# A change to a kernel

A Trainium2 kernel in raw Bass. Each change is traced through the code before it is run; then its result is given, and at the end why.

## The inputs

From the reference program:

~~~python
kernel_name = 'mk_recurrent_d1_jaxref_r8_b64d6f'
~~~

The reference program's inputs, by name, type and shape:

~~~text
L0_attn_hidden_states: float32 [4, 512, 256]
L0_attn_W_qkv: float32 [256, 8192]
L0_attn_W_z: float32 [256, 4096]
L0_attn_W_b: float32 [256, 32]
L0_attn_W_a: float32 [256, 32]
L0_attn_conv_w: float32 [8192, 4]
L0_attn_dt_bias: float32 [32]
L0_attn_A_log: float32 [32]
L0_attn_norm_w: float32 [128]
L0_attn_W_out: float32 [4096, 256]
L0_ffn_W_router: float32 [8, 256]
L0_ffn_W_sgate: float32 [1, 256]
L0_ffn_Ws_gate_up: float32 [256, 1408]
L0_ffn_Ws_down: float32 [704, 256]
L0_ffn_We_gate_up: float32 [8, 256, 352]
L0_ffn_We_down: float32 [8, 176, 256]
~~~

## The kernel

This version passes the check below. Parts that the changes do not touch are left out, as marked.

~~~python
from contextlib import ExitStack
import numpy as np
import concourse.bass as bass
from concourse import mybir
F32 = mybir.dt.float32
BF16 = mybir.dt.bfloat16
ALU = mybir.AluOpType
# ... lines 8 to 13 stand in the diff
REP = NV // NK
C = 128
NC_ = T // C
TILES = BATCH * NC_
U = REP * NC_
STEPS = NK * BATCH
UNITS = STEPS * U
E, I_MOE, I_SH = 8, 176, 704
F = E * I_MOE + I_SH
FT = -(-F // P)
# ... lines 24 to 43 left out
def prepare_block(nc, x, small_w, decay_rows, keep, g_rows, comb_rows):
    cst, xnT, prep = keep["cst"], keep["xnT"], keep["prep"]
    with ExitStack() as ctx:
# ... lines 47 to 90 left out
        xn_ready, xnt_ps, xt_ready, xt_kept = sem("xn_ready"), sem("xnT_ps"), sem("xt_ready"), sem("xnT_kept")
        small_ps, small_out = sem("small_ps"), sem("small_out")
# ... lines 93 to 98 left out
        def _(sp):
            for b in range(BATCH):
# ... lines 101 to 115 left out
        def _(dve):
# ... lines 117 to 121 left out
            dve.wait_ge(loaded, BATCH * 16)
# ... lines 123 to 130 left out
            link(nc.vector.tensor_scalar(diff[:, :], diff[:, :], 0.25, LN_EPS, ALU.mult, ALU.add))
            link(nc.vector.memset(expo[:, :], -0.5))
            nc.vector.scalar_tensor_tensor(var[:, :], var[:, :], 1.0 / D, diff[:, :],
                                           ALU.mult, ALU.add).then_inc(var_ready, 1)
            dve.wait_ge(pow_done, 1)
            a_bv = a_b[:, :].rearrange("p (h b v c) -> p h b v c", h=NK, b=BATCH, v=REP)
            a_av = a_a[:, :].rearrange("p (h b v c) -> p h b v c", h=NK, b=BATCH, v=REP)
# ... lines 138 to 148 stand in the diff
                                          ps_s[k][:, NV:2 * NV].rearrange("p (h o v) -> p h o v", v=REP, o=1)).then_inc(small_out, 1)
                    nc.vector.tensor_copy(routed[:, bass.ds(b * NC_ + c, 1), :],
                                          ps_s[k][:, 2 * NV:NSMALL]).then_inc(small_out, 1)
            dve.wait_ge(small_out, 4 * TILES)
            dve.wait_ge(w_loaded, 64)
            nc.vector.tensor_tensor(a_a[:, :], a_a[:, :], dtb[:, :], ALU.add).then_inc(u_ready, 1)
            link(nc.vector.tensor_reduce(top[:, :], routed[:, :, 0:E], AX.X, ALU.max))
# ... lines 156 to 192 left out
            nc.vector.tensor_tensor(sum_g[:, :], sum_hi[:, :], sum_lo[:, :], ALU.add).then_inc(sumg_ready, 1)
            dve.wait_ge(gam_ready, 1)
            link(nc.vector.tensor_scalar(prep[:, :, NGAM * U:(NGAM + 1) * U], prep[:, :, GAM * U:(GAM + 1) * U],
                                         -1.0, None, ALU.mult))
        @block.gpsimd
        def _(pool):
            pool.wait_ge(var_ready, 1)
# ... lines 200 to 210 stand in the diff
            act.wait_ge(small_out, 4 * TILES)
            act.wait_ge(w_loaded, 64)
            def units(ap):
                return ap.rearrange("p (s u) -> p s u", u=U)
            nc.scalar.activation(prep[:, :, BETA * U:(BETA + 1) * U], units(a_b[:, :]), ACT.Sigmoid).then_inc(act_s, 1)
            nc.scalar.activation(comb[:, :, E:E + 1], routed[:, :, E:E + 1], ACT.Sigmoid).then_inc(sg_ready, 1)
            act.wait_ge(u_ready, 1)
# ... lines 218 to 231 left out
            for k in range(4):
                nc.scalar.activation(rows[:, k, :], ps_t[k % 2][:, :], ACT.Copy,
                                     scale=1.0 if k < 2 else -1.0).then_inc(rows_out, 1)
            act.wait_ge(comb_ps, 1)
            nc.scalar.activation(combT[:, 0, :], ps_s[0][:, 0:P], ACT.Copy).then_inc(comb_out, 1)
            rest = TILES * (E + 1) - P
            nc.scalar.activation(combT[0:rest, 1, :], ps_s[1][0:rest, 0:P], ACT.Copy).then_inc(comb_out, 1)
# ... lines 239 to 250 stand in the diff
                    pe.wait_ge(xt_ready, b * NC_ + c + 1)
                    pe.wait_ge(small_out, TILES + 3 * (b * NC_ + max(c - 1, 0)))
                    for m in range(KT):
                        last = nc.tensor.matmul(ps_s[k][:, 0:NSMALL], xt[:, k, m * P:(m + 1) * P], ws[:, m, :],
                                                start=(m == 0), stop=(m == KT - 1))
                    last.then_inc(small_ps, 1)
            pe.wait_ge(g_ready, 1)
# ... lines 258 to 270 left out
def ffn_block(nc, wg_dram, wu_dram, wd_dram, keep, comb_rows):
    xnT, gate = keep["xnT"], keep["gate"]
    spans = []
    for j in range(FT):
# ... lines 275 to 280 left out
    GROUPS = ((0, 1), (1, 4), (4, 9), (9, FT))
    comb_v = comb_rows.rearrange("(t e) c -> t e c", e=E + 1)
    with ExitStack() as ctx:
# ... lines 284 to 287 left out
        wg = sb("wg", [P, KT, FT * P])
        wu = sb("wu", [P, KT, FT * P])
        wd = sb("wd", [P, FT, D])
        hid = sb("hid", [P, FT, T])
        scale = sb("scale", [P, FT, T])
# ... lines 293 to 297 left out
        g_ps, u_ps, silu_done, prod_done, hid_done = sem("g_ps"), sem("u_ps"), sem("silu_done"), sem("prod_done"), sem("hid_done")
        o_ps, gate_done = sem("o_ps"), sem("gate_done")
        block = ctx.enter_context(nc.Block())
        @block.sync
        def _(sp):
            for k, (j0, j1) in enumerate(GROUPS):
                cols = slice(j0 * P, j1 * P)
                sp.dma_start(wg[:, :, cols], wg_dram[:, :, cols]).then_inc(w_in[k], 16)
                sp.dma_start(wu[:, :, cols], wu_dram[:, :, cols]).then_inc(w_in[k], 16)
            sp.dma_start(wd[:, :, :], wd_dram).then_inc(wd_in, 16)
# ... lines 308 to 351 stand in the diff
                                                    xnT[:, m, bass.ds(b * T, T)], start=(m == 0), stop=(m == KT - 1))
# ... lines 353 to 361 stand in the diff
                    last.then_inc(o_ps, 1)
def recurrent_block(nc, x, w_in_dram, w_z_dram, w_out_dram, norm_dram, keep, g_rows, out):
    cst, xnT, prep, gate = keep["cst"], keep["xnT"], keep["prep"], keep["gate"]
    with ExitStack() as ctx:
        def sb(name, shape, dt=F32):
            return ctx.enter_context(nc.sbuf_tensor(name, shape, dt))
        def sem(name):
# ... lines 369 to 414 left out
        rows_in, cols_in, win_in, wz_in, wout_in, norm_in = (sem(s) for s in ("rows_in", "cols_in", "win_in", "wz_in", "wout_in", "norm_in"))
        init = sem("init")
        passed = sem("passed")
        dt_ps, proj_ps, qk_ps, v_ps, qkT_ps, kk_ps, b1_ps, w_ps, xy_ps = (
            sem(s) for s in ("dt_ps", "proj_ps", "qk_ps", "v_ps", "qkT_ps", "kk_ps", "b1_ps", "w_ps", "xy_ps"))
        z_ps, ks_ps, qs_ps, u_ps, o_ps, gT_ps, out_ps = (
            sem(s) for s in ("z_ps", "ks_ps", "qs_ps", "u_ps", "o_ps", "gT_ps", "out_ps"))
        decay_done, conv0_done, mixed_done, sq_done, qk_done, v_done, qkT_done, w_done = (
            sem(s) for s in ("decay_done", "conv0_done", "mixed_done", "sq_done", "qk_done", "v_done", "qkT_done", "w_done"))
        z_done, fs_done, upd_done, osq_done, gT_done, wout_done = (
            sem(s) for s in ("z_done", "fs_done", "upd_done", "osq_done", "gT_done", "wout_done"))
        tap_done, conv_done, b_done, m_done, kw_done, inv1_done, inv_done = (
            sem(s) for s in ("tap_done", "conv_done", "b_done", "m_done", "kw_done", "inv1_done", "inv_done"))
        r_done, st_done, o_done, gated_done, acc_done = (sem(s) for s in ("r_done", "st_done", "o_done", "gated_done", "acc_done"))
        qk_pow, b1_done, x1_done, bs_done, o_pow = (sem(s) for s in ("qk_pow", "b1_done", "x1_done", "bs_done", "o_pow"))
        x_in, stored, final = sem("x_in"), sem("stored"), sem("final")
        x_back = [t[:, :, :].rearrange("p a n -> p (a n)")[:, 0:NC_ * D] for t in (decay, bmat, conv, mixed)]
        block = ctx.enter_context(nc.Block())
        DEC = 2 * NL
        INV = 4 * NL - 2
        @block.sync
        def _(sp):
            sp.dma_start(norm_w[:, :], norm_dram).then_inc(norm_in, 16)
            sp.dma_start(w_z[:, :, :], w_z_dram[0]).then_inc(wz_in, 16)
# ... lines 439 to 445 stand in the diff
                sp.sem_inc(passed, 1)
                sp.dma_start(w_in[:, :], w_in_dram[bass.ds(i, 1)].rearrange("o p n -> (o p) n")).then_inc(win_in, 16)
# ... lines 448 to 459 stand in the diff
                    sp.sem_inc(passed, 1)
                    sp.wait_ge(fs_done, fs_used)
# ... lines 462 to 468 stand in the diff
                        sp.wait_ge(wout_done, out_used)
# ... lines 470 to 476 stand in the diff
            for b in range(BATCH):
                sp.dma_start(out[b].rearrange("(c p) d -> p c d", p=P), acc[:, b * NC_:(b + 1) * NC_, :]).then_inc(stored, 16)
            sp.wait_ge(stored, 16 * BATCH)
        @block.tensor
        def _(pe):
            ident = cst[:, IDENT:IDENT + P]
            def stage_two(r, tb, n, wloads):
                def read_state(c):
                    pe.wait_ge(st_done, n(5) + (2 * c - 1))
                    pe.wait_ge(upd_done, n(4) + c)
                    pe.wait_ge(o_done, n(4) + c)
                    cs = slice(c * C, (c + 1) * C)
                    nc.tensor.matmul(ps[6][:, 0:REP * P], qkT[r][:, 1, cs], state[:, :], start=True, stop=True).then_inc(ks_ps, 1)
                    nc.tensor.matmul(ps[7][:, 0:REP * P], qkT[r][:, 0, cs], state[:, :], start=True, stop=True).then_inc(qs_ps, 1)
                def solve(c):
                    if c:
                        pe.wait_ge(r_done, n(6) + 2 * c)
                    else:
                        pe.wait_ge(acc_done, n(2))
# ... lines 496 to 499 left out
                    last.then_inc(u_ps, 1)
                def attend(c):
                    pe.wait_ge(upd_done, n(4) + c + 1)
                    if c:
                        pe.wait_ge(fs_done, n(6) + 2 * c)
# ... lines 505 to 511 left out
                    last.then_inc(o_ps, 1)
                def gated_transpose():
                    pe.wait_ge(gated_done, n(8) + 8)
                    for g in range(REP):
                        for c in range(NC_):
                            last = nc.tensor.transpose(ps[6 + g][:, c * C:(c + 1) * C], gated[:, c, g * P:(g + 1) * P], ident)
                        last.then_inc(gT_ps, 1)
                def project_out():
                    pe.wait_ge(gT_done, n(2) + 2)
                    pe.wait_ge(wout_done, wloads)
                    for h in range(2):
# ... lines 523 to 527 left out
                        last.then_inc(out_ps, 1)
                def project_z():
                    pe.wait_ge(wz_in, wloads * 16)
                    for h in range(2):
                        for c in (2 * h, 2 * h + 1):
                            for m in range(KT):
                                last = nc.tensor.matmul(ps[h][:, (c % 2) * D:(c % 2 + 1) * D],
                                                        xnT[:, m, tb * T + c * C:tb * T + (c + 1) * C], w_z[:, m, :],
# ... lines 536 to 547 stand in the diff
                    pe.wait_ge(rows_in, n(32) + 32)
                    for g in range(REP):
                        nc.tensor.matmul(ps[4 + g][:, :], identb[:, :], hide[:, :, :].rearrange("p c t -> p (c t)"),
                                         start=True, stop=False)
                        for c in range(NC_):
                            at = slice((g * NC_ + c) * C, (g * NC_ + c + 1) * C)
                            last = nc.tensor.matmul(ps[4 + g][:, c * C:(c + 1) * C], lrow[:, at], rrow[:, at],
                                                    start=False, stop=(c == NC_ - 1))
                        last.then_inc(dt_ps, 1)
                    project_z()
                    solve(0)
                    pe.wait_ge(win_in, i * 16 + 16)
                    for j in range(4):
                        if j == 2:
                            attend(0)
                            pe.wait_ge(z_done, n(2) + 2)
# ... lines 564 to 566 left out
                        last.then_inc(proj_ps, 1)
                    read_state(1)
                    pe.wait_ge(decay_done, n(2) + 2)
                    for j in range(2):
                        pe.wait_ge(mixed_done, n(4) + j + 1)
                        for c in range(NC_):
                            last = nc.tensor.transpose(ps[4 + j][:, c * C:(c + 1) * C], mixed[:, j, c * C:(c + 1) * C], ident)
                        last.then_inc(qk_ps, 1)
                    solve(1)
                    for j in range(2):
                        pe.wait_ge(mixed_done, n(4) + j + 3)
                        for c in range(NC_):
                            last = nc.tensor.transpose(ps[j][:, c * C:(c + 1) * C], mixed[:, 2 + j, c * C:(c + 1) * C], ident)
                        last.then_inc(v_ps, 1)
                    attend(1)
                    for j in range(2):
                        pe.wait_ge(qk_done, n(8) + 4 * j + 4)
                        for c in range(NC_):
                            last = nc.tensor.transpose(ps[2 + j][:, c * C:(c + 1) * C], qk[:, j * NC_ + c, :], ident)
                        last.then_inc(qkT_ps, 1)
                    read_state(2)
                    pe.wait_ge(qkT_done, n(2) + 2)
                    for j, other in enumerate((1, 0)):
# ... lines 590 to 592 left out
                        last.then_inc(kk_ps, 1)
                    solve(2)
                    attend(2)
                    for g in range(REP):
                        pe.wait_ge(b1_done, n(2) + g + 1)
                        for c in range(NC_):
                            last = nc.tensor.transpose(ps[2 + g][:, c * C:(c + 1) * C], bm1[:, g * NC_ + c, :], ident)
                        last.then_inc(b1_ps, 1)
                    for lv in range(NL):
                        for g in range(REP):
                            pe.wait_ge(bs_done, n(DEC) + 2 * lv + g + 1)
                            if lv == 0:
                                pe.wait_ge(inv1_done, n(2) + g + 1)
                                pe.wait_ge(v_done, n(2) + 2)
                            else:
                                pe.wait_ge(inv_done, n(INV) + 4 * (lv - 1) + 2 * g + 2)
# ... lines 609 to 611 left out
                            last.then_inc(w_ps, 1)
# ... lines 613 to 616 left out
                        for g in range(REP):
                            pe.wait_ge(w_done, n(DEC) + 2 * lv + g + 1)
                            if lv == 0:
                                pe.wait_ge(x1_done, n(2) + g + 1)
                                pe.wait_ge(b_done, n(8) + 8)
                                pe.wait_ge(m_done, n(2) + 2)
                                pe.wait_ge(inv1_done, n(2) + 2)
# ... lines 624 to 629 left out
                                    u = g * NC_ + c
                                    last = nc.tensor.matmul(ps[3 + 2 * g][:, c * C:(c + 1) * C], inv[p][:, u, :], wneg[:, u, :],
                                                            start=True, stop=True)
                            last.then_inc(xy_ps, 1)
                        if lv == 0:
                            solve(3)
                        if lv == NL - 2:
# ... lines 637 to 643 stand in the diff
            for c in range(NC_):
                if c:
                    read_state(c)
                solve(c)
                attend(c)
            gated_transpose()
            project_out()
        @block.scalar
        def _(act):
            def col(r, kind, u):
                return cols[r][:, kind * U + u:kind * U + u + 1]
            def stage_two(r, n):
                def take_updates(c):
                    act.wait_ge(u_ps, n(4) + c + 1)
                    act.wait_ge(o_ps, n(4) + c)
# ... lines 659 to 661 left out
                    last.then_inc(upd_done, 1)
                def take_state_part(c):
                    act.wait_ge(qs_ps, n(3) + c)
                    act.wait_ge(o_done, n(4) + c)
                    for g in range(REP):
                        nc.scalar.activation(from_state[:, g * P:(g + 1) * P], ps[7][:, g * P:(g + 1) * P], ACT.Copy,
                                             scale=col(r, GAM, g * NC_ + c)).then_inc(fs_done, 1)
                def squares(c):
                    act.wait_ge(o_done, n(4) + c + 1)
                    if c == 0:
                        act.wait_ge(o_pow, n(3))
                        act.wait_ge(gT_ps, n(2))
# ... lines 674 to 676 left out
                    last.then_inc(osq_done, 1)
                def take_transposes():
                    act.wait_ge(out_ps, n(2))
                    for g in range(REP):
                        act.wait_ge(gT_ps, n(2) + g + 1)
                        nc.scalar.activation(gatedT[:, g, :], ps[6 + g][:, :], ACT.Copy).then_inc(gT_done, 1)
                def gate_z():
                    act.wait_ge(gated_done, n(8))
                    for h in range(2):
                        act.wait_ge(z_ps, n(2) + h + 1)
                        nc.scalar.activation(z[:, 2 * h:2 * h + 2, :], ps[h][:, :].rearrange("p (c d) -> p c d", c=2),
                                             ACT.Silu).then_inc(z_done, 1)
                return take_updates, take_state_part, squares, take_transposes, gate_z
# ... lines 690 to 695 stand in the diff
            with act.Fori(0, NK) as i:
# ... lines 697 to 703 stand in the diff
                    for g in range(REP):
                        act.wait_ge(dt_ps, n(2) + g + 1)
                        nc.scalar.activation(decay[:, g * NC_:(g + 1) * NC_, :],
                                             ps[4 + g][:, :].rearrange("p (c t) -> p c t", c=NC_), ACT.Exp).then_inc(decay_done, 1)
                    gate_z()
                    if b == 1:
                        act.wait_ge(out_ps, n(2))
                        scale_out_weights(i + 2)
                    take_updates(0)
                    for j in range(4):
                        if j == 2:
                            squares(0)
                        act.wait_ge(proj_ps, n(4) + j + 1)
                        if j == 0:
                            act.wait_ge(mixed_done, n(4))
                        nc.scalar.activation(conv[:, j, :], ps[(2, 3, 0, 1)[j]][:, :], ACT.Copy,
                                             scale=w_in[:, KT * 4 * P + j * KC + KC - 1:KT * 4 * P + (j + 1) * KC]).then_inc(conv0_done, 1)
                    take_state_part(1)
                    act.wait_ge(qk_ps, n(2))
                    for j in range(2):
                        act.wait_ge(conv_done, n(4) + j + 1)
                        nc.scalar.activation(mixed[:, j, :], conv[:, j, :], ACT.Silu).then_inc(mixed_done, 1)
                    take_updates(1)
                    act.wait_ge(v_ps, n(2))
                    act.wait_ge(qk_pow, n(3))
                    for j in range(2):
                        act.wait_ge(qk_ps, n(2) + j + 1)
                        for c in range(NC_):
                            u = j * NC_ + c
                            nc.scalar.activation(kw[p][:, u, :], ps[4 + j][:, c * C:(c + 1) * C], ACT.Square,
                                                 accum_out=qk_sq[:, u:u + 1]).then_inc(sq_done, 1)
                        act.wait_ge(conv_done, n(4) + j + 3)
                        nc.scalar.activation(mixed[:, 2 + j, :], conv[:, 2 + j, :], ACT.Silu).then_inc(mixed_done, 1)
                    squares(1)
                    act.wait_ge(qk_pow, n(3) + 3)
                    act.wait_ge(qkT_ps, n(2))
                    act.wait_ge(kw_done, n(8))
                    for j in range(2):
                        for c in range(NC_):
                            u = j * NC_ + c
                            nc.scalar.activation(qk[:, u, :], ps[4 + j][:, c * C:(c + 1) * C], ACT.Copy,
                                                 scale=qk_r[:, u:u + 1]).then_inc(qk_done, 1)
                    for j in range(2):
                        act.wait_ge(v_ps, n(2) + j + 1)
                        nc.scalar.activation(v[p][:, j * NC_:(j + 1) * NC_, :], ps[j][:, :].rearrange("p (c t) -> p c t", c=NC_),
                                             ACT.Copy).then_inc(v_done, 1)
                    take_state_part(2)
                    for j in range(2):
                        act.wait_ge(qkT_ps, n(2) + j + 1)
                        nc.scalar.activation(qkT[p][:, j, :], ps[2 + j][:, :], ACT.Copy).then_inc(qkT_done, 1)
                    take_updates(2)
                    squares(2)
                    for lv in range(NL):
                        for g in range(REP):
                            act.wait_ge(w_ps, n(DEC) + 2 * lv + g + 1)
                            act.wait_ge(xy_ps, n(DEC) + max(2 * lv + g - 1, 0))
                            nc.scalar.activation(wneg[:, g * NC_:(g + 1) * NC_, :],
                                                 ps[g][:, :].rearrange("p (c t) -> p c t", c=NC_), ACT.Copy,
                                                 scale=-1.0).then_inc(w_done, 1)
                        if lv == 0:
                            take_state_part(3)
                            take_updates(3)
                        if lv == 1:
                            squares(3)
# ... lines 768 to 774 stand in the diff
                if c:
                    take_state_part(c)
                take_updates(c)
                squares(c)
            take_transposes()
        @block.vector
        def _(dve):
            def col(r, kind, u):
                return cols[r][:, kind * U + u:kind * U + u + 1]
            def stage_two(r, tb, n):
                def residual(c):
                    dve.wait_ge(ks_ps, n(3) + c)
                    dve.wait_ge(u_ps, n(4) + c)
                    for g in range(REP):
                        u = g * NC_ + c
                        nc.vector.scalar_tensor_tensor(resid[:, g * P:(g + 1) * P], ps[6][:, g * P:(g + 1) * P],
                                                       col(r, NGAM, u), v[r][:, u, :], ALU.mult, ALU.add).then_inc(r_done, 1)
                def output(c):
                    dve.wait_ge(o_ps, n(4) + c + 1)
                    if c == 0:
                        dve.wait_ge(osq_done, n(4))
                    else:
                        dve.wait_ge(fs_done, n(6) + 2 * c)
                    if c < NC_ - 1:
                        dve.wait_ge(st_done, n(5) + max(2 * c - 1, 0))
                        for g in range(REP):
# ... lines 801 to 803 left out
                            if c:
                                nc.vector.scalar_tensor_tensor(state[:, part], state[:, part], col(r, GAMC, u), kv,
                                                               ALU.mult, ALU.add).then_inc(st_done, 1)
                        if c == 0:
                            nc.vector.tensor_copy(state[:, :], ps[7][:, REP * P:2 * REP * P]).then_inc(st_done, 1)
                    if c:
                        nc.vector.tensor_tensor(o[:, c, :], ps[7][:, 0:REP * P], from_state[:, :], ALU.add).then_inc(o_done, 1)
                    else:
                        nc.vector.tensor_copy(o[:, c, :], ps[7][:, 0:REP * P]).then_inc(o_done, 1)
                def gating():
                    dve.wait_ge(o_pow, n(3) + 3)
                    dve.wait_ge(o_done, n(4) + 4)
                    dve.wait_ge(z_done, n(2) + 2)
                    dve.wait_ge(gT_ps, n(2))
                    for g in range(REP):
                        for c in range(NC_):
                            u = g * NC_ + c
                            part = slice(g * P, (g + 1) * P)
                            nc.vector.scalar_tensor_tensor(gated[:, c, part], o[:, c, part], o_r[:, u:u + 1], z[:, c, part],
                                                           ALU.mult, ALU.mult).then_inc(gated_done, 1)
                def add_out():
                    for h in range(2):
                        dve.wait_ge(out_ps, n(2) + h + 1)
                        at = slice(tb * NC_ + 2 * h, tb * NC_ + 2 * h + 2)
# ... lines 828 to 833 stand in the diff
            for t in (qkT[1], v[1], kw[1], scores[1], inv[1]):
                nc.vector.memset(t[:, :, :], 0.0)
            nc.vector.memset(eps8[:, :], L2_EPS)
            nc.vector.memset(half8[:, :], -0.5)
            nc.vector.memset(inv128[:, :], 1.0 / P)
            nc.vector.memset(qk_scale8[:, 0:NC_], float(P) ** -0.5)
            nc.vector.memset(qk_scale8[:, NC_:U], 1.0).then_inc(init, 1)
            nc.vector.memset(cols[1][:, :], 0.0).then_inc(init, 1)
            nc.vector.tensor_copy(identb[:, :], cst[:, IDENT:IDENT + P]).then_inc(init, 1)
            nc.vector.tensor_copy(hide[:, :, :], cst[:, HIDE:HIDE + P].unsqueeze(1).to_broadcast([P, NC_, C])).then_inc(init, 1)
            dve.wait_ge(init, 5)
            with dve.Fori(0, NK) as i:
# ... lines 846 to 852 stand in the diff
                            shift = KC - 1 - t
                            for j in pair:
                                k = 4 * KT * P + j * KC + t
                                if t == 0:
                                    dve.wait_ge(conv0_done, n(4) + j + 1)
                                else:
                                    dve.wait_ge(tap_done, n(12) + 3 * pair[0] + 2 * (t - 1) + (j - pair[0]) + 1)
                                last = nc.vector.scalar_tensor_tensor(
                                    conv[:, j, shift:T], ps[(2, 3, 0, 1)[j]][:, 0:T - shift], w_in[:, k:k + 1],
                                    conv[:, j, shift:T], ALU.mult, ALU.add).then_inc(tap_done, 1)
                        for j in pair:
                            dve.wait_ge(tap_done, n(12) + 3 * pair[0] + 5 + (j - pair[0]))
                            nc.vector.nop().then_inc(conv_done, 1)
                    output(0)
                    taps((0, 1))
                    residual(1)
                    taps((2, 3))
                    output(1)
                    residual(2)
                    dve.wait_ge(qk_done, n(8) + 8)
                    dve.wait_ge(cols_in, n(16) + 16)
                    dve.wait_ge(o_ps, n(4) + 2)
                    for u in range(U):
                        nc.vector.tensor_scalar(kw[p][:, u, :], qk[:, NC_ + u % NC_, :], col(p, WSUF, u), None,
                                                ALU.mult).then_inc(kw_done, 1)
                    dve.wait_ge(kk_ps, n(2) + 1)
                    dve.wait_ge(decay_done, n(2) + 2)
                    dve.wait_ge(bs_done, n(DEC))
                    for u in range(U):
                        c = u % NC_
                        nc.vector.scalar_tensor_tensor(bmat[:, u, :], ps[4][:, c * C:(c + 1) * C], col(p, BETA, u),
                                                       decay[:, u, :], ALU.mult, ALU.mult).then_inc(b_done, 1)
                    dve.wait_ge(kk_ps, n(2) + 2)
                    for g in range(REP):
                        us = slice(g * NC_, (g + 1) * NC_)
                        nc.vector.tensor_tensor(scores[p][:, us, :], ps[5][:, :].rearrange("p (c t) -> p c t", c=NC_),
                                                decay[:, us, :], ALU.mult).then_inc(m_done, 1)
                    output(2)
                    ident4 = cst[:, IDENT:IDENT + P].unsqueeze(1).to_broadcast([P, NC_, P])
                    dve.wait_ge(w_ps, n(DEC))
                    dve.wait_ge(xy_ps, n(DEC))
                    for g in range(REP):
                        dve.wait_ge(b1_ps, n(2) + g + 1)
                        us = slice(g * NC_, (g + 1) * NC_)
                        nc.vector.tensor_tensor(invT[:, us, :], ps[2 + g][:, :].rearrange("p (c t) -> p c t", c=NC_),
                                                ident4, ALU.add).then_inc(inv1_done, 1)
                    for lv in range(NL):
# ... lines 900 to 903 left out
                        for g in range(REP):
                            us = slice(g * NC_, (g + 1) * NC_)
                            dve.wait_ge(xy_ps, n(DEC) + 2 * lv + g + 1)
                            if lv == 0:
                                dve.wait_ge(x1_done, n(2) + g + 1)
                            else:
                                dve.wait_ge(inv_done, n(INV) + 4 * (lv - 1) + 2 * g + 2)
                            nc.vector.tensor_tensor(inv[p][:, us, :], ps[2 + 2 * g][:, :].rearrange("p (c t) -> p c t", c=NC_),
                                                    inv[p][:, us, :], ALU.add).then_inc(inv_done, 1)
                            if lv < NL - 1:
                                nc.vector.tensor_tensor(invT[:, us, :], ps[3 + 2 * g][:, :].rearrange("p (c t) -> p c t", c=NC_),
                                                        invT[:, us, :], ALU.add).then_inc(inv_done, 1)
                        if lv == NL - 3:
# ... lines 917 to 923 stand in the diff
                    residual(c)
                output(c)
            gating()
            add_out()
            for b in range(BATCH):
                at = slice(b * NC_, (b + 1) * NC_)
                if b == 0:
                    dve.wait_ge(acc_done, n_end(2) + 2)
                nc.vector.tensor_tensor(acc[:, at, :], acc[:, at, :], gate[:, at, :], ALU.mult).then_inc(acc_done, 1)
                dve.wait_ge(acc_done, n_end(2) + 3 + b)
                if b == 0:
                    dve.wait_ge(x_in, 16 * BATCH)
                nc.vector.tensor_tensor(acc[:, at, :].rearrange("p c d -> p (c d)"), acc[:, at, :].rearrange("p c d -> p (c d)"),
                                        x_back[b], ALU.add).then_inc(final, 1)
        @block.gpsimd
        def _(pool):
            def output_norms(n):
                pool.wait_ge(osq_done, n(4) + 4)
                pool.wait_ge(gated_done, n(8))
                nc.gpsimd.tensor_tensor(o_t[:, :], o_sq[:, :], inv128[:, :], ALU.mult).then_inc(o_pow, 1)
                pool.wait_ge(o_pow, n(3) + 1)
# ... lines 945 to 956 stand in the diff
                    pool.wait_ge(qk_pow, n(3) + 1)
                    nc.gpsimd.tensor_tensor(qk_p[:, :], qk_t[:, :], half8[:, :], ALU.pow).then_inc(qk_pow, 1)
                    pool.wait_ge(qk_pow, n(3) + 2)
                    nc.gpsimd.tensor_tensor(qk_r[:, :], qk_p[:, :], qk_scale8[:, :], ALU.mult).then_inc(qk_pow, 1)
                    def masked(dst, g, at):
                        mask = cst[:, at:at + P].unsqueeze(1).to_broadcast([P, NC_, P])
                        return nc.gpsimd.tensor_tensor(dst, bmat[:, g * NC_:(g + 1) * NC_, :], mask, ALU.mult)
                    pool.wait_ge(b1_ps, n(2))
                    for g in range(REP):
                        us = slice(g * NC_, (g + 1) * NC_)
                        pool.wait_ge(b_done, n(8) + NC_ * (g + 1))
                        masked(bm1[:, us, :], g, MERGE1).then_inc(b1_done, 1)
                    ident4 = cst[:, IDENT:IDENT + P].unsqueeze(1).to_broadcast([P, NC_, P])
                    pool.wait_ge(u_ps, n(4))
                    for lv in range(NL):
                        for g in range(REP):
                            us = slice(g * NC_, (g + 1) * NC_)
                            pool.wait_ge(w_ps, n(DEC) + max(2 * (lv - 2) + g + 1, 0))
                            masked(bs[g][lv % 2][:, :, :], g, MERGE2 + lv * P).then_inc(bs_done, 1)
                            if lv == 0:
                                pool.wait_ge(b1_done, n(2) + g + 1)
                                nc.gpsimd.tensor_tensor(inv[p][:, us, :], bm1[:, us, :], ident4, ALU.add).then_inc(x1_done, 1)
# ... lines 979 to 985 stand in the diff
    with ExitStack() as ctx:
        def sb(name, shape):
            return ctx.enter_context(nc.sbuf_tensor(name, shape, F32))
        keep = {
            "cst": sb("cst", [P, NCONST]),
            "xnT": sb("xnT", [P, KT, BATCH * T]),
            "gate": sb("gate", [P, TILES, D]),
            "prep": sb("prep", [P, STEPS, KINDS * U]),
# ... lines 994 to 1000 left out
def kernel(**inputs):
# ... lines 1002 to 1006 left out
    def padded(w):
        return np.concatenate([w, np.zeros((FT * P - F,) + w.shape[1:], w.dtype)])
    def by_unit(row):
        return np.broadcast_to(row.reshape(NK, 1, REP, 1), (NK, BATCH, REP, NC_)).reshape(UNITS)
# ... lines 1011 to 1022 left out
    data = {
# ... lines 1024 to 1029 left out
        "ffn_down": down.reshape(FT, P, D).transpose(1, 0, 2),
# ... lines 1031 to 1041 left out
    out = nc.dram_tensor("out", [BATCH, T, D], F32, kind="ExternalOutput").ap()
# ... lines 1043 to 1045 left out
~~~

## The check

Each version is built for the chip and then run in the instruction-level simulator with its race detector on. The run must end, and the outputs must be finite and agree with the reference within bounds. A version can fail by a data race, a semaphore race, a deadlock, NaN or inf, wrong values, a read of memory that it has not written, or a refusal by the build. The simulator fills memory that was never written with NaN and refuses most reads of bytes that still belong to an earlier tile. The race detector takes semaphore waits and drains, with what follows from them, as order. Queue order serves between TensorE's matmuls and transposes, except in the row-tile case below; on another engine it does not order a compute instruction's write after an earlier compute instruction's read, whatever the distance. It also counts as data races, when nothing orders them, two engines on one PSUM bank and 32-partition quadrant, reads included; two matmuls from different row tiles of one tiling mode into one bank and quadrant; and two Pool instructions in which different Q7 cores both read or both write the same 16 partitions, the cores being counted from each operand's start partition. A wait on an engine's compute instruction covers its earlier compute instructions. Most reads of SBUF or PSUM bytes last written under another tensor's name are refused, padding included.

## Change 1, to the kernel above

~~~diff
--- before.py
+++ after.py
@@ -8,6 +8,7 @@
 ACT = mybir.ActivationFunctionType
 AX = mybir.AxisListType
 P = 128
+BASE = 1
 BATCH, T, D = 4, 512, 256
 KT = D // P
 NV, NK, KC = 32, 16, 4
@@ -138,11 +139,11 @@
             with dve.Fori(0, BATCH) as b:
                 for c in range(NC_):
                     k = c % 2
-                    dve.wait_ge(xnt_ps, b * NC_ + max(c - 1, 0))
+                    dve.wait_ge(xnt_ps, b * NC_ + max(c - 1, 0) + BASE)
                     nc.vector.tensor_scalar(xn[:, k, :], xs[:, bass.ds(b * NC_ + c, 1), :],
                                             mean[:, bass.ds(b * NC_ + c, 1)], rstd[:, bass.ds(b * NC_ + c, 1)],
                                             ALU.subtract, ALU.mult).then_inc(xn_ready, 1)
-                    dve.wait_ge(small_ps, b * NC_ + c + 1)
+                    dve.wait_ge(small_ps, b * NC_ + c + 1 + BASE)
                     nc.vector.tensor_copy(a_bv[:, :, bass.ds(b, 1), :, c],
                                           ps_s[k][:, 0:NV].rearrange("p (h o v) -> p h o v", v=REP, o=1)).then_inc(small_out, 1)
                     nc.vector.tensor_copy(a_av[:, :, bass.ds(b, 1), :, c],
@@ -200,11 +201,12 @@
             nc.gpsimd.tensor_tensor(rstd[:, :], var[:, :], expo[:, :], ALU.pow).then_inc(pow_done, 1)
         @block.scalar
         def _(act):
+            act.sem_inc(xt_kept, BASE)
             with act.Fori(0, BATCH) as b:
                 for c in range(NC_):
                     k = c % 2
-                    act.wait_ge(xnt_ps, b * NC_ + c + 1)
-                    act.wait_ge(small_ps, b * NC_ + max(c - 1, 0))
+                    act.wait_ge(xnt_ps, b * NC_ + c + 1 + BASE)
+                    act.wait_ge(small_ps, b * NC_ + max(c - 1, 0) + BASE)
                     nc.scalar.activation(xt[:, k, :], ps_t[k][:, 0:D], ACT.Copy).then_inc(xt_ready, 1)
                     nc.scalar.activation(xnT[:, :, bass.ds((b * NC_ + c) * P, P)],
                                          ps_t[k][:, 0:D].rearrange("p (k t) -> p k t", k=KT), ACT.Copy).then_inc(xt_kept, 1)
@@ -239,12 +241,14 @@
         @block.tensor
         def _(pe):
             ident = cst[:, IDENT:IDENT + P]
+            pe.sem_inc(xnt_ps, BASE)
+            pe.sem_inc(small_ps, BASE)
             pe.wait_ge(w_loaded, 64)
             with pe.Fori(0, BATCH) as b:
                 for c in range(NC_):
                     k = c % 2
                     pe.wait_ge(xn_ready, b * NC_ + c + 1)
-                    pe.wait_ge(xt_kept, b * NC_ + max(c - 1, 0))
+                    pe.wait_ge(xt_kept, b * NC_ + max(c - 1, 0) + BASE)
                     for m in range(KT):
                         last = nc.tensor.transpose(ps_t[k][:, m * P:(m + 1) * P], xn[:, k, m * P:(m + 1) * P], ident)
                     last.then_inc(xnt_ps, 1)
@@ -308,44 +312,49 @@
         @block.gpsimd
         def _(pool):
             with pool.Fori(0, BATCH) as b:
-                pool.wait_ge(hid_done, b * FT)
+                pool.wait_ge(hid_done, b * FT + BASE)
                 for j, p0, p1, e in spans:
                     src = comb_v[bass.ds(b * NC_, NC_), e, :].unsqueeze(0).to_broadcast([p1 - p0, NC_, P])
                     nc.gpsimd.dma_start(scale[p0:p1, j, :].rearrange("p (c t) -> p c t", c=NC_), src).then_inc(scale_in, 16)
         @block.scalar
         def _(act):
+            act.sem_inc(silu_done, BASE)
+            act.sem_inc(gate_done, BASE)
             with act.Fori(0, BATCH) as b:
                 for j in range(FT):
                     act.wait_ge(g_ps, b * FT + j + 1)
-                    act.wait_ge(hid_done, b * FT + max(j - 1, 0))
+                    act.wait_ge(hid_done, b * FT + max(j - 1, 0) + BASE)
                     nc.scalar.activation(silu_g[:, j % 2, :], ps_g[j % 2][:, :], ACT.Silu).then_inc(silu_done, 1)
                 for c in range(NC_):
-                    act.wait_ge(o_ps, b * NC_ + c + 1)
+                    act.wait_ge(o_ps, b * NC_ + c + 1 + BASE)
                     nc.scalar.activation(gate[:, bass.ds(b * NC_ + c, 1), :], ps_o[c % 2][:, 0:D],
                                          ACT.Silu).then_inc(gate_done, 1)
         @block.vector
         def _(dve):
+            dve.sem_inc(prod_done, BASE)
+            dve.sem_inc(hid_done, BASE)
             with dve.Fori(0, BATCH) as b:
                 dve.wait_ge(scale_in, b * (16 * len(spans)) + 16 * len(spans))
                 for j in range(FT):
-                    dve.wait_ge(silu_done, b * FT + j + 1)
+                    dve.wait_ge(silu_done, b * FT + j + 1 + BASE)
                     dve.wait_ge(u_ps, b * FT + j + 1)
                     if j == 0:
-                        dve.wait_ge(o_ps, b * NC_)
+                        dve.wait_ge(o_ps, b * NC_ + BASE)
                     nc.vector.tensor_tensor(silu_g[:, j % 2, :], ps_u[j % 2][:, :], silu_g[:, j % 2, :],
                                             ALU.mult).then_inc(prod_done, 1)
-                    dve.wait_ge(prod_done, b * FT + j + 1)
+                    dve.wait_ge(prod_done, b * FT + j + 1 + BASE)
                     nc.vector.tensor_tensor(hid[:, j, :], silu_g[:, j % 2, :], scale[:, j, :],
                                             ALU.mult).then_inc(hid_done, 1)
         @block.tensor
         def _(pe):
+            pe.sem_inc(o_ps, BASE)
             with pe.Fori(0, BATCH) as b:
                 for j in range(FT):
                     for k, (j0, _) in enumerate(GROUPS):
                         if j == j0:
                             pe.wait_ge(w_in[k], 32)
-                    pe.wait_ge(silu_done, b * FT + max(j - 1, 0))
-                    pe.wait_ge(prod_done, b * FT + max(j - 1, 0))
+                    pe.wait_ge(silu_done, b * FT + max(j - 1, 0) + BASE)
+                    pe.wait_ge(prod_done, b * FT + max(j - 1, 0) + BASE)
                     for w, ps, done in ((wg, ps_g, g_ps), (wu, ps_u, u_ps)):
                         for m in range(KT):
                             last = nc.tensor.matmul(ps[j % 2][:, :], w[:, m, j * P:(j + 1) * P],
@@ -353,9 +362,9 @@
                         last.then_inc(done, 1)
                 pe.wait_ge(wd_in, 16)
                 for c in range(NC_):
-                    pe.wait_ge(gate_done, b * NC_ + max(c - 1, 0))
+                    pe.wait_ge(gate_done, b * NC_ + max(c - 1, 0) + BASE)
                     if c == 0:
-                        pe.wait_ge(hid_done, b * FT + FT)
+                        pe.wait_ge(hid_done, b * FT + FT + BASE)
                     for j in range(FT):
                         last = nc.tensor.matmul(ps_o[c % 2][:, 0:D], hid[:, j, c * P:(c + 1) * P], wd[:, j, :],
                                                 start=(j == 0), stop=(j == FT - 1))
@@ -439,7 +448,7 @@
             sp.dma_start(w_out[:, :, :], w_out_dram[0]).then_inc(wout_in, 16)
             sp.wait_ge(init, 1)
             with sp.Fori(0, NK) as i:
-                proj_used, taps_used = sp.snap(i * (4 * BATCH)), sp.snap(i * (12 * BATCH))
+                proj_used, taps_used = sp.snap(i * (4 * BATCH) + BASE), sp.snap(i * (12 * BATCH) + BASE)
                 sp.wait_ge(proj_ps, proj_used)
                 sp.sem_inc(passed, 1)
                 sp.wait_ge(tap_done, taps_used)
@@ -448,12 +457,12 @@
                 for b in range(BATCH):
                     step = sp.snap(i * BATCH + b)
                     at = sp.snap(step * (U * C))
-                    rows_used = sp.snap(step * 2)
+                    rows_used = sp.snap(step * 2 + BASE)
                     sp.wait_ge(dt_ps, rows_used)
                     sp.sem_inc(passed, 1)
                     sp.dma_start(lrow[1:4:2, :], g_rows[2:4, bass.ds(at, U * C)]).then_inc(rows_in, 16)
                     sp.dma_start(rrow[0:3:2, :], g_rows[0:2, bass.ds(at, U * C)]).then_inc(rows_in, 16)
-                    upd_used, st_used, fs_used = sp.snap(step * 4), sp.snap(step * 5), sp.snap(step * 6)
+                    upd_used, st_used, fs_used = sp.snap(step * 4 + BASE), sp.snap(step * 5 + BASE), sp.snap(step * 6 + BASE)
                     sp.wait_ge(upd_done, upd_used)
                     sp.sem_inc(passed, 1)
                     sp.wait_ge(st_done, st_used)
@@ -462,7 +471,7 @@
                     sp.sem_inc(passed, 1)
                     sp.dma_start(cols[b % 2][:, :], prep[:, bass.ds(step, 1), :]).then_inc(cols_in, 16)
                     if b == 0:
-                        z_used, out_used = sp.snap(i * (2 * BATCH) + 2), sp.snap(i + 1)
+                        z_used, out_used = sp.snap(i * (2 * BATCH) + 2 + BASE), sp.snap(i + 1)
                         sp.wait_ge(z_ps, z_used)
                         sp.sem_inc(passed, 1)
                         sp.dma_start(w_z[:, :, :], w_z_dram[bass.ds(i, 1)].rearrange("o p k n -> (o p) k n")).then_inc(wz_in, 16)
@@ -470,7 +479,7 @@
                         sp.sem_inc(passed, 1)
                         sp.dma_start(w_out[:, :, :], w_out_dram[bass.ds(i, 1)].rearrange("o p v n -> (o p) v n")).then_inc(wout_in, 16)
             for k, (used, count) in enumerate(((m_done, 2), (bs_done, DEC), (mixed_done, 4), (v_ps, 2))):
-                sp.wait_ge(used, STEPS * count)
+                sp.wait_ge(used, STEPS * count + BASE)
                 sp.dma_start(x_back[k].rearrange("p (c d) -> p c d", c=NC_),
                              x[k].rearrange("(c p) d -> p c d", p=P)).then_inc(x_in, 16)
             sp.wait_ge(final, BATCH)
@@ -536,12 +545,15 @@
                                                         start=(m == 0), stop=(m == KT - 1))
                         last.then_inc(z_ps, 1)
                 return read_state, solve, attend, gated_transpose, project_out, project_z
+            for s in (dt_ps, proj_ps, qk_ps, v_ps, qkT_ps, kk_ps, b1_ps, w_ps, xy_ps,
+                      z_ps, ks_ps, qs_ps, u_ps, o_ps, gT_ps, out_ps):
+                pe.sem_inc(s, BASE)
             pe.wait_ge(init, 5)
             with pe.Fori(0, NK) as i:
                 for b in range(BATCH):
                     p = b % 2
                     def n(k, i=i, b=b):
-                        return i * (k * BATCH) + k * b
+                        return i * (k * BATCH) + k * b + BASE
                     read_state, solve, attend, gated_transpose, project_out, project_z = stage_two(
                         1 - p, (b - 1) % BATCH, n, i + (1 if b == 0 else 2))
                     pe.wait_ge(inv_done, n(INV))
@@ -637,7 +649,7 @@
                             gated_transpose()
                     project_out()
             def n_end(k):
-                return STEPS * k
+                return STEPS * k + BASE
             read_state, solve, attend, gated_transpose, project_out, project_z = stage_two(1, BATCH - 1, n_end, NK + 1)
             pe.wait_ge(inv_done, n_end(INV))
             project_z()
@@ -690,6 +702,9 @@
             def scale_out_weights(loads):
                 act.wait_ge(wout_in, loads * 16)
                 nc.scalar.activation(w_outn[:, :, :], w_out[:, :, :], ACT.Copy, scale=norm_w[:, 0:1]).then_inc(wout_done, 1)
+            for s in (decay_done, conv0_done, mixed_done, sq_done, qk_done, v_done, qkT_done, w_done,
+                      z_done, fs_done, upd_done, osq_done, gT_done):
+                act.sem_inc(s, BASE)
             act.wait_ge(norm_in, 16)
             act.wait_ge(init, 5)
             scale_out_weights(1)
@@ -697,7 +712,7 @@
                 for b in range(BATCH):
                     p = b % 2
                     def n(k, i=i, b=b):
-                        return i * (k * BATCH) + k * b
+                        return i * (k * BATCH) + k * b + BASE
                     take_updates, take_state_part, squares, take_transposes, gate_z = stage_two(1 - p, n)
                     act.wait_ge(b_done, n(8))
                     act.wait_ge(m_done, n(2))
@@ -768,7 +783,7 @@
                         if lv == NL - 2:
                             take_transposes()
             def n_end(k):
-                return STEPS * k
+                return STEPS * k + BASE
             take_updates, take_state_part, squares, take_transposes, gate_z = stage_two(1, n_end)
             gate_z()
             for c in range(NC_):
@@ -828,6 +843,9 @@
                         nc.vector.tensor_tensor(acc[:, at, :], ps[6 + h][:, :].rearrange("p (c d) -> p c d", c=2),
                                                 acc[:, at, :], ALU.add).then_inc(acc_done, 1)
                 return residual, output, gating, add_out
+            for s in (tap_done, conv_done, b_done, m_done, kw_done, inv1_done, inv_done,
+                      r_done, st_done, o_done, gated_done, acc_done):
+                dve.sem_inc(s, BASE)
             nc.vector.memset(lrow[:, :], 1.0)
             nc.vector.memset(rrow[:, :], 1.0).then_inc(init, 1)
             nc.vector.memset(acc[:, :, :], 0.0)
@@ -846,7 +864,7 @@
                 for b in range(BATCH):
                     p = b % 2
                     def n(k, i=i, b=b):
-                        return i * (k * BATCH) + k * b
+                        return i * (k * BATCH) + k * b + BASE
                     residual, output, gating, add_out = stage_two(1 - p, (b - 1) % BATCH, n)
                     def taps(pair):
                         for t in range(KC - 1):
@@ -917,7 +935,7 @@
                             gating()
                     add_out()
             def n_end(k):
-                return STEPS * k
+                return STEPS * k + BASE
             residual, output, gating, add_out = stage_two(1, BATCH - 1, n_end)
             for c in range(NC_):
                 if c:
@@ -945,12 +963,14 @@
                 nc.gpsimd.tensor_tensor(o_t[:, :], o_t[:, :], eps8[:, :], ALU.add).then_inc(o_pow, 1)
                 pool.wait_ge(o_pow, n(3) + 2)
                 nc.gpsimd.tensor_tensor(o_r[:, :], o_t[:, :], half8[:, :], ALU.pow).then_inc(o_pow, 1)
+            for s in (qk_pow, b1_done, x1_done, bs_done, o_pow):
+                pool.sem_inc(s, BASE)
             pool.wait_ge(init, 5)
             with pool.Fori(0, NK) as i:
                 for b in range(BATCH):
                     p = b % 2
                     def n(k, i=i, b=b):
-                        return i * (k * BATCH) + k * b
+                        return i * (k * BATCH) + k * b + BASE
                     pool.wait_ge(sq_done, n(8) + 8)
                     pool.wait_ge(qk_done, n(8))
                     nc.gpsimd.tensor_tensor(qk_t[:, :], qk_sq[:, :], eps8[:, :], ALU.add).then_inc(qk_pow, 1)
@@ -979,7 +999,7 @@
                         if lv == 2:
                             output_norms(n)
             def n_end(k):
-                return STEPS * k
+                return STEPS * k + BASE
             output_norms(n_end)
 _INS = ["x", "small_w", "decay_rows", "consts", "ffn_gate", "ffn_up", "ffn_down", "w_in", "w_z", "w_out", "norm_w"]
 def program(nc, a, out):
~~~

### Trace

1. Hunks in order.
 - `BASE = 1` is defined.
 - `prepare_block`, DVE: waits on `xnt_ps` and `small_ps` gain BASE.
 - ACT there: `act.sem_inc(xt_kept, BASE)`, and waits on `xnt_ps`, `small_ps` gain BASE.
 - PE there: `sem_inc` on `xnt_ps`, `small_ps`; the wait on `xt_kept` gains BASE.
 - `ffn_block`: raises of `silu_done`, `gate_done` (ACT), `prod_done`, `hid_done` (DVE), `o_ps` (PE); waits on these gain BASE on Pool, ACT, DVE and PE.
 - `recurrent_block`, SP: `proj_used`, `taps_used`, `rows_used`, `upd_used`, `st_used`, `fs_used`, `z_used` and the `x_back` waits gain BASE; `out_used` does not.
 - PE, ACT, DVE, Pool: a loop of `sem_inc` over their own semaphores, and `n(k)` and `n_end(k)` return BASE more. No buffer, bank or shape changes.

2. `prepare_block`. Question: does any raised semaphore keep a plain wait? `xnt_ps`: PE raises it to 1, then one increment per tile. At b=0, c=0, DVE waits for 0+0+1 = 1, met by the raise, and ACT waits for 0+0+1+1 = 2, met by the first transposes. At b=1, c=2, ACT waits for 4+2+1+1 = 8, the seventh tile's increment plus the raise. At b=3, c=3 it waits for 17 = 16+1. `small_ps` goes the same way. `xt_kept` starts at 1 on ACT; PE waits for 1, 1, 2, 3, ... and finds the same tile as before. `xn_ready`, `xt_ready` and `small_out` are neither raised nor shifted. The printed waits balance; lines 218 to 231 and 258 to 270 are left out.

3. The order of a raise against engine increments. Each `sem_inc` sits in the queue of the engine that alone increments that semaphore, ahead of its first instruction. The Trainium skill's PSUM page warns that a sequencer increment may fire before prior engine work is complete, but here no prior work of the block is to be covered. The raise only comes early, and every threshold moved by the same 1. A consumer waiting for 1 gets exactly what a wait for 0 gave before, and no distinct increments compete for it.

4. `ffn_block`. `hid_done` starts at 1: Pool waits for b*FT+1, PE for b*FT+FT+1. With F = 8*176+704 = 2112, FT = 17: at b=0 PE waits for 18 = 17+1, at b=3 for 69 = 68+1. `silu_done`: DVE j=0 waits for 2, the first activation. `prod_done`: DVE j=0 waits for 2, its own first product. `o_ps`: ACT waits for 2 at c=0, DVE for b*4+1. `gate_done`: PE waits for 1, 1, 2, 3 in b=0. `g_ps`, `u_ps`, `scale_in`, `w_in` and `wd_in` are unraised with plain waits. This block balances.

5. SP in `recurrent_block`. `proj_ps`, `tap_done`, `dt_ps`, `upd_done`, `st_done`, `fs_done` and `z_ps` are all in the raised lists and their snaps hold BASE. `out_used = i + 1` goes to `wout_done`, which is absent from ACT's list, so plain is right. In the tail, `m_done`, `bs_done`, `mixed_done` and `v_ps` are raised and their waits are `STEPS * count + BASE`. SP balances.

6. The `n(k)` helper is shared, so every semaphore compared against `n(...)` has to be raised, or its wait has to take `BASE` off again. Question: is each one? On PE: `inv_done`, `st_done`, `upd_done`, `o_done`, `r_done`, `acc_done`, `fs_done`, `gated_done`, `gT_done`, `z_done`, `decay_done`, `mixed_done`, `qk_done`, `qkT_done`, `b1_done`, `bs_done`, `inv1_done`, `v_done`, `w_done`, `x1_done`, `b_done`, `m_done` are raised. One more stands directly after `pe.wait_ge(inv_done, n(INV))`: `pe.wait_ge(rows_in, n(32) + 32)`. `rows_in` is a DMA semaphore, incremented only by `sp.dma_start(lrow[1:4:2, :], ...).then_inc(rows_in, 16)` and the `rrow` one. It is in none of the four raised lists, SP has no `sem_inc` on it, and the diff leaves this wait unchanged.

7. Numbers for `rows_in`. Step 0 (i=0, b=0): `n(32)` = 0+0+1 = 1, so PE waits for 33. SP's step 0: `rows_used` = 0+1 = 1, `dt_ps` was raised to 1, so it passes and the two DMAs bring `rows_in` to 32. The next `rows_in` DMAs belong to step 1, behind `sp.wait_ge(dt_ps, rows_used)` with `rows_used` = 2+1 = 3. `dt_ps` stands at 1 and its other increments are PE's `last.then_inc(dt_ps, 1)` for g=0, 1, both after the `rows_in` wait. PE needs 33 and holds 32; SP needs 3 and holds 1. Neither can move.

8. Can anything break that cycle? SP's step 0 still waits on `upd_done`, `st_done` and `fs_done` at 1, and `z_ps` at 0+2+1 = 3; this last one needs two increments from `project_z()`, which PE runs after the `rows_in` wait. So SP stops inside step 0 at `z_used`, even before step 1. PE does reach the wait: `inv_done` is raised to 1 and `n(INV)` = 1, and `init` reaches 5. The cycle is PE on `rows_in`, SP on `z_ps`.

9. Remaining places. DVE has `dve.wait_ge(cols_in, n(16) + 16)`: 17 in step 0, while one DMA gives 16. This is the same mismatch on the other DMA semaphore, met later. `gT_ps`, `ks_ps`, `kk_ps` and `qk_pow` are raised. `win_in` uses `i * 16 + 16` and `wz_in` uses `wloads * 16`, without `n`.

10. Weighing. The first two blocks should run as before. In the recurrent block PE stops in the first step at 33 against 32, on every schedule, before any dependent data is touched. A data or semaphore race from shifted counts would need progress past that point. The forecast is a hang.

Verdict before the run: it deadlocks (chance of passing: 2 in 100).

### Result

The version deadlocked.

~~~text
DeadlockException: Deadlock detected!
simulate(): machine quiescent with 41 timeline(s) still parked — deadlock:
  core 0 I-1245: parked on SemWait { wait: SyncWait { sync_type: semaphore, id: 158, ant_name: Some("z_ps"), wait_mode: sem_ge_reg, wait_value: None, wait_reg: Some("SP_tmp_1242") }, receive_overhead_ns: 0 }
  core 0 I-1435: parked on SemWait { wait: SyncWait { sync_type: semaphore, id: 141, ant_name: Some("rows_in"), wait_mode: sem_ge_reg, wait_value: None, wait_reg: Some("PE_tmp_1432") }, receive_overhead_ns: 29 }
  core 0 I-3191: parked on SemWait { wait: SyncWait { sync_type: semaphore, id: 149, ant_name: Some("dt_ps"), wait_mode: sem_ge_reg, wait_value: None, wait_reg: Some("Activation_tmp_3188") }, receive_overhead_ns: 8 }
[cut]
~~~

## Trying a fix

Steps 7 and 8 found it: I-1435 is PE at `rows_in`, 33 against 32, and I-1245 is SP at `z_ps`, 3 against 1. I-3191 is ACT at `dt_ps`. `return ... + BASE` shifted it; step 9's `cols_in` slips likewise. Both waits must shed BASE; the message is cut.

~~~diff
--- before.py
+++ after.py
@@ -558,5 +558,5 @@
                         1 - p, (b - 1) % BATCH, n, i + (1 if b == 0 else 2))
                     pe.wait_ge(inv_done, n(INV))
-                    pe.wait_ge(rows_in, n(32) + 32)
+                    pe.wait_ge(rows_in, n(32) + 32 - BASE)
                     for g in range(REP):
                         nc.tensor.matmul(ps[4 + g][:, :], identb[:, :], hide[:, :, :].rearrange("p c t -> p (c t)"),
@@ -889,5 +889,5 @@
                     residual(2)
                     dve.wait_ge(qk_done, n(8) + 8)
-                    dve.wait_ge(cols_in, n(16) + 16)
+                    dve.wait_ge(cols_in, n(16) + 16 - BASE)
                     dve.wait_ge(o_ps, n(4) + 2)
                     for u in range(U):
~~~

In step 0 PE now waits for 32 and DVE for 16, exactly what the DMAs bring, and every later step gets back its count from before the change. The printed waits on raised semaphores all carry BASE, so no second mismatch shows. What remains is a left-out line that uses `n` with an unraised semaphore, or one the first hang hid; this weighs little against a pass. Chance of passing: 92 in 100.

The patched version passed the check.

The pass confirms that nothing beyond these two waits kept the version from passing in the simulator; the patched version was not run on a chip. The patch cures the fault: PE and DVE now ask for the 32 and 16 that the DMAs bring in step 0. It adds no order and gives up no part of the change. The hunks ran only together, so neither is proven alone. No other printed wait needs mending.

## Why change 1 failed

The rule comes from the code: a wait value may carry `BASE` only if its semaphore was raised by `BASE`. Before the change nothing was raised and `n(k)` held no offset, so one helper served engine and DMA semaphores alike.

A chip would hang too. The Trainium skill's page on debugging hangs lists an unsatisfiable set of semaphore waits as a cause.

The trace in hindsight. The forecast was right, with the real cause. Steps 6 and 8 decide the case, and they hold. Step 7 is false in "SP needs 3 and holds 1": it places SP at step 1's `dt_ps` wait, while SP is parked earlier, in step 0, on `z_ps`, with the same 3 against 1. Step 8 corrects this. Step 9's second fault, `cols_in` at 17 against 16, is real by the count, and the patched version does not have it; that stop by itself was not run. Step 2 noted left-out lines, and they did not matter.

To carry over. When a shared helper for wait values gains an offset, list every semaphore compared through it and check that each is raised by that offset, or that its wait takes the offset off again. Look first at those that only DMAs increment.
